# A change to a kernel

A Trainium2 kernel in Tile. Each change is traced through the code before it is run; then its result is given, and at the end why.

## The inputs

From the reference program:

~~~python
kernel_name = 'mk_conv_seq_d1_conv_nchw512_3e84c6'
def setup_inputs(seed: int = 0):
    np.random.seed(seed)
    _w = jnp.asarray
    def _rec_inputs():
        import jax
        import jax.numpy as jnp
        _gk = jax.random.key(seed)
        x = -0.0001732 + 1 * jax.random.normal(jax.random.fold_in(_gk, 1), (4, 512, 48, 48), jnp.float32)
        return x
    x = _rec_inputs()
    def _L0_conv_setup():
        import math
        import jax, jax.numpy as jnp
        import numpy as np
        EPS = 1e-05
        NUM_GROUPS = 32
        def _group_norm(x, scale, bias):
            b, c, h, w = x.shape
            xr = x.reshape(b, NUM_GROUPS, c // NUM_GROUPS, h, w)
            mean = xr.mean(axis=(2, 3, 4), keepdims=True)
            var = xr.var(axis=(2, 3, 4), keepdims=True)
            xn = ((xr - mean) * jax.lax.rsqrt(var + EPS)).reshape(b, c, h, w)
            return xn * scale[None, :, None, None] + bias[None, :, None, None]
        key = jax.random.key(seed)
        ks = jax.random.split(key, 4)
        B, C, H, W = (4, 512, 48, 48)
        return {'x': jax.random.normal(ks[0], (B, C, H, W), dtype=jnp.float32), 'gn_scale': jnp.ones((C,), dtype=jnp.float32), 'gn_bias': jnp.zeros((C,), dtype=jnp.float32), 'qkv_w': jax.random.normal(ks[1], (3 * C, C), dtype=jnp.float32) * (1.0 / math.sqrt(C)), 'qkv_b': jnp.zeros((3 * C,), dtype=jnp.float32), 'proj_w': jax.random.normal(ks[2], (C, C), dtype=jnp.float32) * (1.0 / math.sqrt(C)), 'proj_b': jnp.zeros((C,), dtype=jnp.float32), 'num_heads': 8}
    _L0_conv_all = _L0_conv_setup()
    _L0_conv_in = {k: v for k, v in _L0_conv_all.items() if k in ('gn_scale', 'gn_bias', 'qkv_w', 'qkv_b', 'proj_w', 'proj_b', )}
    del _L0_conv_all
    return {
        "x": x,
        "L0_conv_gn_scale": _L0_conv_in["gn_scale"],
        "L0_conv_gn_bias": _L0_conv_in["gn_bias"],
        "L0_conv_qkv_w": _L0_conv_in["qkv_w"],
        "L0_conv_qkv_b": _L0_conv_in["qkv_b"],
        "L0_conv_proj_w": _L0_conv_in["proj_w"],
        "L0_conv_proj_b": _L0_conv_in["proj_b"],
    }
~~~

## The kernel

This version passes the check below. Parts that the changes do not touch are left out, as marked.

~~~python
import math
from collections import deque
from contextlib import ExitStack
import numpy as np
import concourse.bass as bass
import concourse.tile as tile
from concourse import mybir
from concourse._compat import with_exitstack
from concourse.masks import make_identity
F32 = mybir.dt.float32
F32R = mybir.dt.float32r
F16 = mybir.dt.float16
I32 = mybir.dt.int32
AF = mybir.ActivationFunctionType
ALU = mybir.AluOpType
AX = mybir.AxisListType
PSUM = bass.MemoryType.PSUM
DRAM = bass.MemoryType.DRAM
B, C, T = 4, 512, 48 * 48
HEADS, D = 8, 64
GROUP = C // 32
EPS = 1e-5
P = 128
NC = C // P
NPAIR = HEADS // 2
NG = B * NPAIR
NT = T // P
SCALE = float(np.float16(1.0 / math.sqrt(math.sqrt(D))))
BURST = 3
BEHIND = 2
LAG = 2
GTB = 384
GNB = T // GTB
GTPB = GTB // P
QB = 512
QBLOCKS = [(o, min(QB, T - o)) for o in range(0, T, QB)]
NQ = len(QBLOCKS)
SUM_MIN, SUM_MAX = 256.0, 60000.0
IDLE = {"sync": 62, "scalar": 27, "gpsimd": 64, "tensor": 190}
# ... lines 40 to 51 left out
):
    nc = tc.nc
    const = ctx.enter_context(tc.tile_pool(name="const", bufs=1))
    xpool = ctx.enter_context(tc.tile_pool(name="xpool", bufs=2))
    blkp = ctx.enter_context(tc.tile_pool(name="blkp", bufs=2))
    apool = ctx.enter_context(tc.tile_pool(name="apool", bufs=5))
    ppool = ctx.enter_context(tc.tile_pool(name="ppool", bufs=4))
    work = ctx.enter_context(tc.tile_pool(name="work", bufs=2))
    ps_s = ctx.enter_context(tc.tile_pool(name="ps_s", bufs=2, space=PSUM))
    ps_av = ctx.enter_context(tc.tile_pool(name="ps_av", bufs=1, space=PSUM))
    ps_m = ctx.enter_context(tc.tile_pool(name="ps_m", bufs=2, space=PSUM))
    ps_w = ctx.enter_context(tc.tile_pool(name="ps_w", bufs=1, space=PSUM))
    def load_x(b):
        chunks = []
        for c in range(NC):
            t = xpool.tile([P, T], F32, tag=f"x{c}", name=f"x_{b}_{c}")
            for h in range(2):
                cols = bass.ts(h, T // 2)
                nc.sync.dma_start(t[:, cols], x[b, bass.ts(c, P), cols])
            chunks.append(t)
        return chunks
    xs = {0: load_x(0)}
    gsc = const.tile([P, NC], F32, name="gsc")
    gbi = const.tile([P, NC], F32, name="gbi")
    bqkv = const.tile([P, 3 * NC], F32, name="bqkv")
    bproj = const.tile([P, NC], F32, name="bproj")
    wqkv = const.tile([P, NC, 3 * C], F32, name="wqkv")
    wproj = const.tile([P, NC, C], F32, name="wproj")
# ... lines 80 to 83 left out
    for part in (1, 0, 2):
# ... lines 85 to 89 left out
    ident = const.tile([P, P], F16, name="ident")
    make_identity(nc, ident)
    gmat = const.tile([P, P // GROUP, GROUP], F32, name="gmat")
# ... lines 93 to 104 left out
    mhalf = const.tile([P, NC], F32, name="mhalf")
    nc.gpsimd.memset(mhalf, -0.5)
    bqk = const.tile([P, 2 * NC], F32, name="bqk")
    nc.vector.tensor_scalar(bqk, bqkv[:, : 2 * NC], SCALE, None, ALU.mult)
    kq = []
    for s in range(2):
        ke = const.tile([P, T], F16, name=f"ke{s}")
        ko = const.tile([P, T], F16, name=f"ko{s}")
        qe = const.tile([P, T], F16, name=f"qe{s}")
        qo = const.tile([P, T], F16, name=f"qo{s}")
        vv = const.tile([P, NT, 2, D + 1], F16, name=f"vv{s}")
# ... lines 116 to 121 left out
    sums = []
    for s in range(2):
        t = const.tile([P, GTB], F32, name=f"sums{s}")
# ... lines 125 to 127 left out
    def norm_items(b):
        mv = work.tile([P, NC, 2], F32, tag="mv", name=f"mv_{b}")
        items = []
        def chunk(c):
            st = work.tile([P, GNB, 6], F32, tag="st", name=f"st_{b}_{c}")
            for j in range(GNB):
                nc.vector.bn_stats(st[:, j, :], xs[b][c][:, bass.ts(j, GTB)])
            nc.vector.bn_aggr(mv[:, c, :], st.rearrange("p j s -> p (j s)"))
        def finish():
            pm = ps_w.tile([P, NC], F32, tag="pw", name=f"gmean_{b}")
            nc.tensor.matmul(pm, gmat2, mv[:, :, 0], start=True, stop=True)
            mean = work.tile([P, NC], F32, tag="gmean", name=f"mean_{b}")
            nc.vector.tensor_copy(mean, pm)
            dev = work.tile([P, NC], F32, tag="gdev", name=f"dev_{b}")
            nc.vector.tensor_tensor(dev, mv[:, :, 0], mean, ALU.subtract)
            dev2 = work.tile([P, NC], F32, tag="gdev2", name=f"dev2_{b}")
            nc.vector.tensor_tensor(dev2, dev, dev, ALU.mult)
            var = work.tile([P, NC], F32, tag="gvar", name=f"var_{b}")
            nc.vector.tensor_tensor(var, mv[:, :, 1], dev2, ALU.add)
            pv = ps_w.tile([P, NC], F32, tag="pw", name=f"gvar_{b}")
            nc.tensor.matmul(pv, gmat2, var, start=True, stop=True)
            veps = work.tile([P, NC], F32, tag="veps", name=f"veps_{b}")
            nc.vector.tensor_scalar(veps, pv, EPS, None, ALU.add)
            rstd = work.tile([P, NC], F32, tag="rstd", name=f"rstd_{b}")
            nc.gpsimd.tensor_tensor(rstd, veps, mhalf, ALU.pow)
            ga = work.tile([P, NC], F32, tag="ga", name=f"ga_{b}")
            nc.vector.tensor_tensor(ga, rstd, gsc, ALU.mult)
            mga = work.tile([P, NC], F32, tag="mga", name=f"mga_{b}")
            nc.vector.tensor_tensor(mga, mean, ga, ALU.mult)
            gb = work.tile([P, NC], F32, tag="gb", name=f"gb_{b}")
# ... lines 158 to 163 left out
    def pair_items(g):
        b, pr = divmod(g, NPAIR)
        ke, ko, qe, qo, vv = kq[g % 2]
        hn, pw = {}, {}
        items = []
        def load_hn(key, j):
            t = blkp.tile([P, NC, GTB], F32, tag="blk", name=f"hn_{g}_{key}")
# ... lines 171 to 181 left out
        def mm(part, key, c, name):
            if c == 0:
                pw[name] = ps_w.tile([P, GTB], F32, tag="pw", name=f"{name}_{g}")
            o = part * C + pr * P
            nc.tensor.matmul(
                pw[name],
                wqkv[:, c, o : o + P],
                hn[key][:, c, :],
                start=(c == 0),
                stop=(c == NC - 1),
            )
        def project(part, key, name, done):
            for c in range(NC):
                def one(c=c):
                    mm(part, key, c, name)
                    if c == NC - 1:
                        done(pw[name])
                items.append((0.64, one))
        def put_qk(part, j, even, odd):
            def done(ps):
                col = part * NPAIR + pr
                for lo, t in ((0, even), (D, odd)):
                    nc.scalar.activation(
                        t[lo : lo + D, bass.ts(j, GTB)],
                        ps[lo : lo + D, :],
                        AF.Identity,
                        bias=bqk[lo : lo + D, col : col + 1],
                        scale=SCALE,
                    )
            return done
        def put_v(j):
            def done(ps):
                vt = work.tile([P, GTB], F16, tag="vt", name=f"vt_{g}_{j}")
                col = 2 * NPAIR + pr
                nc.scalar.activation(vt, ps, AF.Identity, bias=bqkv[:, col : col + 1])
                pt = ps_w.tile([P, GTPB, 2, D], F16, tag="pw", name=f"vtr_{g}_{j}")
                for i in range(GTPB):
                    nc.tensor.transpose(
                        pt[:, i, :, :].rearrange("p h d -> p (h d)"),
                        vt[:, bass.ts(i, P)],
                        ident,
                    )
                nc.vector.tensor_copy(vv[:, bass.ts(j, GTPB), :, 0:D], pt)
            return done
        def max_tile(j, i, s, mx):
            t0 = (j * GTPB + i) * P
            for h, (q, k) in enumerate(((qe, ke), (qo, ko))):
                lo = h * D
                pm = ps_m.tile([P, GTB], F32, tag="pm", name=f"pm_{g}_{j}_{i}_{s}_{h}")
# ... lines 231 to 238 left out
        def put_max(j, mx):
            nm = work.tile([P, 2, GTPB], F32, tag="nm", name=f"nm_{g}_{j}")
            nc.vector.tensor_reduce(nm, mx, AX.X, ALU.max, negate=True)
            hl = work.tile([P, 2, GTPB, 2], F16, tag="hl", name=f"hl_{g}_{j}")
            nc.vector.tensor_copy(hl[:, :, :, 0], nm)
            nc.vector.tensor_tensor(hl[:, :, :, 1], nm, hl[:, :, :, 0], ALU.subtract)
            pt = ps_w.tile([P, GTB], F32, tag="pw", name=f"mt_{g}_{j}")
# ... lines 246 to 258 left out
        for j in range(GNB):
# ... lines 260 to 263 left out
            def new_mx(j=j, mx=mx):
                mx[0] = work.tile([P, 2, GTPB, GNB], F32, tag="mx", name=f"mx_{g}_{j}")
# ... lines 266 to 275 left out
    def proj_items(b, j):
        cols = bass.ts(j, GTB)
        at, pw = {}, {}
        def load():
            at[0] = blkp.tile([P, NC, GTB], F32, tag="blk", name=f"a32_{b}_{j}")
            for c in range(NC):
                nc.gpsimd.tensor_copy(at[0][:, c, :], atts[b * NPAIR + c][:, cols])
        def one(o, c):
            if c == 0:
                pw[o] = ps_w.tile([P, GTB], F32, tag="pw", name=f"pr_{b}_{j}_{o}")
            nc.tensor.matmul(
                pw[o],
                wproj[:, c, bass.ts(o, P)],
                at[0][:, c, :],
                start=(c == 0),
                stop=(c == NC - 1),
            )
            if c == NC - 1:
                xt = xs[b][o][:, cols]
                nc.vector.scalar_tensor_tensor(
                    xt, pw[o], bproj[:, o : o + 1], xt, ALU.add, ALU.add
                )
                nc.sync.dma_start(out[b, bass.ts(o, P), cols], xt)
        items = [(0.0, load)]
        for o in range(NC):
            for c in range(NC):
                items.append((0.64, lambda o=o, c=c: one(o, c)))
        return items
    def attend(g, items):
        ke, ko, qe, qo, vv = kq[g % 2]
        heads = ((ke, qe, D + 2), (ko, qo, P))
        att = apool.tile([P, T], F16, tag="att", name=f"att_{g}")
        atts[g] = att
        steps = [(j, h, s) for j in range(GNB) for h in range(2) for s in range(NT // 2)]
        total = sum(w for w, _ in items) or 1.0
        done, nxt = 0.0, 0
        pt, av, avs = {}, {}, {}
        def scores(k):
            j, h, s = steps[k]
            kk, qq, rows = heads[h]
            ps = ps_s.tile([P, 2, 512], F32, tag="ps", name=f"ps_{g}_{k}")
            for i in range(2):
                nc.tensor.matmul(
                    ps[:, i, :GTB],
                    kk[0:rows, bass.ts(2 * s + i, P)],
                    qq[0:rows, bass.ts(j, GTB)],
                    start=True,
                    stop=True,
                )
            pt[k] = ppool.tile([P, 2, GTB], F16, tag="p", name=f"p_{g}_{k}")
            nc.scalar.activation(pt[k], ps[:, :, :GTB], AF.Exp)
        def values(k):
            j, h, s = steps[k]
            if s == 0:
                av[0] = ps_av.tile([D + 1, GTB], F32, tag="av", name=f"av_{g}_{j}_{h}")
            for i in range(2):
                nc.tensor.matmul(
                    av[0],
                    vv[:, 2 * s + i, h, :],
                    pt[k][:, i, :],
                    start=(s == 0 and i == 0),
                    stop=(s == NT // 2 - 1 and i == 1),
                )
            del pt[k]
            if s < NT // 2 - 1:
                return
            if h == 0:
                avs[j] = work.tile([P, GTB], F32, tag="avs", bufs=3, name=f"avs_{g}_{j}")
# ... lines 344 to 349 left out
            inv = work.tile([P, GTB], F32, tag="inv", name=f"inv_{g}_{j}")
            nc.vector.reciprocal(inv[0:97, :], sm[0:97, :])
            for jj in (j - 1, j):
                r = 64 * (jj % 2)
                ib = work.tile([P, GTB], F32, tag="ib", name=f"ib_{g}_{jj}")
# ... lines 355 to 358 left out
                )
        n = len(steps)
        for k in range(n + LAG):
            if k < n:
                scores(k)
            share = total * (k + 1) / (n - 4)
            while nxt < len(items) and done <= share:
                w, run = items[nxt]
                run()
                done += w
                nxt += 1
            if k >= LAG:
                values(k - LAG)
        while nxt < len(items):
            items[nxt][1]()
            nxt += 1
    def merged(items, at_block):
        found = []
        for it in items:
            if it[0] == "block":
                found += at_block(it[1])
            else:
                found.append(it)
        return found
    nothing = lambda j: []
    for _, run in norm_items(0) + merged(pair_items(0), nothing):
        run()
    last = B * NPAIR - 1
    for g in range(last + 1):
        b, pr = divmod(g, NPAIR)
        items = []
        if pr == 1 and b + 1 < B:
            xs[b + 1] = load_x(b + 1)
        if pr == 2 and b + 1 < B:
            items += norm_items(b + 1)
        if g < last:
            at_block = nothing
            if pr == 0 and b > 0:
# ... lines 397 to 415 left out
):
    nc = tc.nc
    RES = NC
    const = ctx.enter_context(tc.tile_pool(name="const", bufs=1))
    xpool = ctx.enter_context(tc.tile_pool(name="xpool", bufs=1))
    qkp = ctx.enter_context(tc.tile_pool(name="qkp", bufs=3))
    vpool = ctx.enter_context(tc.tile_pool(name="vpool", bufs=1))
    apool = ctx.enter_context(tc.tile_pool(name="apool", bufs=2 * NPAIR - 1))
    ppool = ctx.enter_context(tc.tile_pool(name="ppool", bufs=3))
    work = ctx.enter_context(tc.tile_pool(name="work", bufs=2))
    small = ctx.enter_context(tc.tile_pool(name="small", bufs=2))
    dram = ctx.enter_context(tc.tile_pool(name="dram", bufs=4, space=DRAM))
    ps_s = ctx.enter_context(tc.tile_pool(name="ps_s", bufs=3, space=PSUM))
    ps_av = ctx.enter_context(tc.tile_pool(name="ps_av", bufs=1, space=PSUM))
    ps_w = ctx.enter_context(tc.tile_pool(name="ps_w", bufs=1, space=PSUM))
    hn = {}
    SPARE = {(1, 2): lambda c: ("res", RES), (1, 3): lambda c: (f"a32_{c}", 1)}
    def load_x(b, j, c, engine):
        o, n = QBLOCKS[j]
        name = f"x_{b}_{c}_{j}"
        if (b, j) in SPARE:
            tag, bufs = SPARE[b, j](c)
            t = work.tile([P, n], F32, tag=tag, bufs=bufs, name=name)
        else:
            t = xpool.tile([P, n], F32, tag=f"x{c}_{j}", name=name)
        engine.dma_start(t, x[b, bass.ts(c, P), o : o + n])
        hn[b, c, j] = t
    def load_block(b, j):
        for c in range(NC):
            load_x(b, j, c, nc.sync)
    gsc = const.tile([P, NC], F32, name="gsc")
    gbi = const.tile([P, NC], F32, name="gbi")
    bqkv = const.tile([P, 3 * NC], F32, name="bqkv")
    bproj = const.tile([P, NC], F32, name="bproj")
    wqkv = const.tile([P, NC, 3 * C], F32, name="wqkv")
# ... lines 451 to 453 left out
    nc.gpsimd.dma_start(bproj, proj_b)
    def load_w(part, cols, engine):
        cols = slice(part * C + cols.start, part * C + cols.stop)
        engine.dma_start(
            wqkv[:, :, cols], qkv_wT[:, cols].rearrange("(c p) o -> p c o", p=P)
        )
    for c in range(NC):
        for j in range(NQ):
            load_x(0, j, c, nc.scalar if c == 0 and j % 2 else nc.sync)
        if c == 0:
            load_w(1, slice(0, P), nc.scalar)
            load_w(0, slice(0, P), nc.scalar)
    load_w(1, slice(P, C), nc.sync)
    load_w(0, slice(P, C), nc.sync)
    load_w(2, slice(0, C), nc.sync)
    bv = const.tile([P, C], F32, name="bv")
    brow = dram.tile([1, C], F32, tag="brow", bufs=1, name="brow")
    nc.sync.dma_start(
        brow.rearrange("a (n p) -> a n p", p=P),
        qkv_b[:, 2 * NC :].rearrange("p n -> n p").unsqueeze(0),
    )
    nc.sync.dma_start(bv, brow.to_broadcast((P, C)))
    whi = const.tile([P, NC, C], F32R, name="whi")
    wlo = const.tile([P, NC, C], F32R, name="wlo")
    wproj = {}
    def load_wproj(c):
        wproj[c] = work.tile([P, C], F32, tag="res", bufs=RES, name=f"wproj_{c}")
        nc.sync.dma_start(wproj[c], proj_wT[bass.ts(c, P), :])
    def split_wproj(c):
        w = wproj.pop(c)
        nc.vector.tensor_copy(whi[:, c, :], w)
        nc.vector.tensor_tensor(
            wlo[:, c, :], w, whi[:, c, :].bitcast(F32), ALU.subtract
        )
    mhalf = const.tile([P, 2], F32, name="mhalf")
    nc.gpsimd.memset(mhalf, -0.5)
    ones = const.tile([P, 1], F32, name="ones")
    nc.gpsimd.memset(ones, 1.0)
    ones16 = const.tile([P, D], F16, name="ones16")
    nc.gpsimd.memset(ones16, 1.0)
    share = const.tile([P, P // GROUP, GROUP], F32, name="share")
# ... lines 495 to 505 left out
    fine = const.tile([P, 2 * QB // P], F32, name="fine")
    nc.gpsimd.memset(fine, 1.0)
    alone = [True]
    def chain_bank(name):
        if alone[0]:
            return ps_s.tile([P, 2, QB], F32, tag="ps", name=name)[:, 0, :]
        return ps_w.tile([P, QB], F32, tag="pw", name=name)
    def small_bank(name):
        return ps_w.tile([P, QB], F32, tag="pw", name=name)
    stat, coef, ab = {}, {}, {}
    ALL = range(NC)
    SQ = 32
    NGROUP = SQ // GROUP
    moments = const.tile([P, 3, SQ], F32, name="moments")
    nc.gpsimd.memset(moments, 1.0)
    def stats(b, j, c):
        if b not in stat:
            stat[b] = small.tile([P, NC, NQ, 6], F32, tag="st", bufs=1, name=f"st_{b}")
        nc.vector.bn_stats(stat[b][:, c, j, :], hn[b, c, j])
    def aggregate(b, chunks=ALL):
        for c in chunks:
            nc.vector.bn_aggr(
                moments[:, 1:, c], stat[b][:, c].rearrange("p j s -> p (j s)")
            )
    def small_tile(n, tag):
        return small.tile([P, n], F32, tag=tag, bufs=1, name=tag)
    def group_scale(b, chunks=ALL):
# ... lines 533 to 539 left out
        veps = small_tile(NGROUP, "veps")
        nc.vector.tensor_scalar(veps, grouped[:, :, 1], EPS, None, ALU.add)
        rstd = small_tile(NGROUP, "rstd")
        nc.gpsimd.tensor_tensor(rstd, veps, mhalf, ALU.pow)
        both = small_tile(SQ * 2, "both").rearrange("p (s c) -> p s c", s=2)
        spread = both.rearrange("p s (g j) -> p s g j", g=NGROUP)
        nc.vector.tensor_copy(
            spread[:, 0], grouped[:, :, 0:1].to_broadcast((P, NGROUP, GROUP))
        )
        coef[b, chunks[0]] = both, spread, rstd
    def coefficients(b, chunks=ALL):
        both, spread, rstd = coef.pop((b, chunks[0]))
        nc.vector.tensor_copy(
            spread[:, 1], rstd.unsqueeze(2).to_broadcast((P, NGROUP, GROUP))
        )
        cols = small_tile(SQ * 2, "cols").rearrange("p (s c) -> p s c", s=2)
        nc.vector.transpose(cols, both)
        cs = slice(chunks[0], chunks[-1] + 1)
        ga, mga, gb = (
            small.tile([P, NC], F32, tag=f"{n}{chunks[0] % 2}", name=f"{n}_{b}")[:, cs]
# ... lines 560 to 566 left out
    def scale_bias(c, tag, col, mg):
        ga, gb = (small_tile(1, f"{n}_{tag}") for n in ("ga", "gb"))
        nc.vector.tensor_tensor(ga, col, gsc[:, c : c + 1], ALU.mult)
        nc.vector.tensor_scalar(gb, col, mg, gbi[:, c : c + 1], ALU.mult, ALU.add)
        ab[0, c] = ga, gb
    def shifted(c, tag, mean):
        mg = small_tile(1, f"mg_{tag}")
        nc.vector.scalar_tensor_tensor(
            mg, mean, -1.0, gsc[:, c : c + 1], ALU.mult, ALU.mult
        )
        return mg
    def by_scalar(t, scale, bias):
        nc.scalar.activation(t, t, AF.Identity, bias=bias, scale=scale)
    def by_vector(t, scale, bias):
        nc.vector.tensor_scalar(t, t, scale, bias, ALU.mult, ALU.add)
    def first_group(meanwhile):
        c = 0
# ... lines 584 to 586 left out
        pv = ps_s.tile([P, 2, QB], F32, tag="ps", name="first_vars")[:, 0, 0:1]
        dev, dev2, veps, rstd = (
            small_tile(1, f"first_{n}") for n in ("dev", "dev2", "veps", "rstd")
        )
        nc.tensor.matmul(pm, by, mean, start=True, stop=True)
        nc.tensor.matmul(pv, by, var, start=True, stop=False)
        nc.vector.tensor_tensor(dev, mean, pm, ALU.subtract)
        nc.vector.tensor_tensor(dev2, dev, dev, ALU.mult)
        nc.tensor.matmul(pv, by, dev2, start=False, stop=True)
        mg = shifted(c, "a", pm)
        small_first, then = hn[0, c, NQ - 1], hn[0, c, 0]
        by_scalar(small_first, gsc[:, c : c + 1], mg)
        by_scalar(then, gsc[:, c : c + 1], mg)
        nc.vector.tensor_scalar(veps, pv, EPS, None, ALU.add)
        nc.gpsimd.tensor_tensor(rstd, veps, mhalf[:, 0:1], ALU.pow)
        meanwhile()
# ... lines 603 to 605 left out
        for j in range(1, NQ - 1):
            by_scalar(hn[0, c, j], *ab[0, c])
    def next_group(c):
        tag = "ab"[c % 2]
        def by_group(t):
            return t.rearrange("p (g j) -> p g j", g=NGROUP)
        def to_channels(t):
            return t.unsqueeze(2).to_broadcast((P, NGROUP, GROUP))
        aggregate(0, (c,))
        turned = small_tile(SQ * 3, "turned")
# ... lines 616 to 619 left out
        veps, rstd = small_tile(NGROUP, "veps"), small_tile(NGROUP, "rstd")
        nc.vector.tensor_scalar(veps, grouped[:, :, 1], EPS, None, ALU.add)
        nc.gpsimd.tensor_tensor(rstd, veps, mhalf, ALU.pow)
        means, mean_cols = small_tile(SQ, "means"), small_tile(SQ, "mean_cols")
        nc.vector.tensor_copy(by_group(means), to_channels(grouped[:, :, 0]))
        nc.vector.transpose(mean_cols, means)
        mg = shifted(c, tag, mean_cols[:, c : c + 1])
        first = hn[0, c, NQ - 1]
        by_scalar(first, gsc[:, c : c + 1], mg)
        scales, cols = small_tile(SQ, "scales"), small_tile(SQ, "cols")
        nc.vector.tensor_copy(by_group(scales), to_channels(rstd))
        nc.vector.transpose(cols, scales)
        by_scalar(first, cols[:, c : c + 1], gbi[:, c : c + 1])
        scale_bias(c, tag, cols[:, c : c + 1], mg)
        for j in range(NQ - 1):
            by_scalar(hn[0, c, j], *ab[0, c])
    def norm(b, j, c):
        t = hn[b, c, j]
        ga, gb = ab[b, c]
        nc.vector.tensor_scalar(t, t, ga, gb, ALU.mult, ALU.add)
    def piece(us, run, first=False, last=False, when=None):
        return [us, run, first, last, when, 0, NG]
    def chain_pieces(us, one, steps):
        def run(chunks):
            for c in chunks:
                one(c)
        return [
            piece(us * len(chunks), lambda chunks=chunks: run(chunks), i == 0, last)
            for i, chunks in enumerate(steps)
            for last in (i == len(steps) - 1,)
        ]
    idle_left = dict(IDLE)
    def idle_once(*engines):
        for engine in engines:
            if idle_left[engine] > 0:
                idle_left[engine] -= 1
                getattr(nc, engine).nop("place", nofuse=True)
    HALVES = (range(NC // 2), range(NC // 2, NC))
    WHOLE = (range(NC),)
    qk = {}
    def qk_steps(g, part, j, bank=None):
# ... lines 661 to 663 left out
        def one(c):
            if g not in qk:
                qk[g] = [
                    qkp.tile([P, T], F16, tag=a, name=f"{a}_{g}") for a in ("q", "k")
                ]
            if c == 0 and bank is None:
                pw[0] = chain_bank(f"pqk_{g}_{part}_{j}")
            w0 = part * C + pr * P
            for lo in (0, D):
                nc.tensor.matmul(
                    pw[0][lo : lo + D, :n],
                    wqkv[:, c, w0 + lo : w0 + lo + D],
                    hn[b, c, j],
                    start=(c == 0),
                    stop=(c == NC - 1),
                )
                idle_once("tensor")
            def evacuate():
                col = part * NPAIR + pr
                nc.vector.tensor_scalar(
                    qk[g][part][:, o : o + n],
                    pw[0][:, :n],
                    bqkv[:, col : col + 1],
                    SCALE,
                    ALU.add,
                    ALU.mult,
                )
            if bank is not None:
                return evacuate
            if c == NC - 1:
                evacuate()
        return one
    def qk_chain(g, part, j):
        n = QBLOCKS[j][1]
        steps = qk_steps(g, part, j)
        return chain_pieces(n / 600.0, steps, HALVES if n == QB else WHOLE)
    vv = {}
    def v_chain(b, half, i):
        cols = bass.ts(half, C // 2)
        pw = {}
        def one(a):
            if a == 0:
                if i == 0:
                    vv[b, half] = vpool.tile(
                        [P, NT, C // 2], F16, tag=f"v{half}", name=f"v{half}_{b}"
                    )
                pw[0] = chain_bank(f"pv_{b}_{half}_{i}").rearrange(
                    "p (a n) -> p a n", a=2
                )
            at = (i + a) * P % QB
            for c in range(NC):
                for lo in (0, D):
                    nc.tensor.matmul(
                        pw[0][lo : lo + D, a, :],
                        hn[b, c, i * P // QB][:, at + lo : at + lo + D],
                        wqkv[:, c, 2 * C + half * C // 2 :][:, : C // 2],
                        start=(c == 0),
                        stop=(c == NC - 1),
                    )
            if a == 1:
                nc.vector.tensor_tensor(
                    vv[b, half][:, i : i + 2, :],
                    pw[0],
                    bv[:, cols].unsqueeze(1).to_broadcast((P, 2, C // 2)),
                    ALU.add,
                )
        return chain_pieces(1.72, one, (range(1), range(1, 2)))
# ... lines 731 to 740 left out
    def rows_of(dram_tensor, b, j, chunks):
        o, n = QBLOCKS[j]
        found = dram_tensor[b, chunks[0] * P : (chunks[-1] + 1) * P, o : o + n]
        return found.rearrange("(m p) n -> p m n", p=P)
    def residual(b, j, chunks):
        n = QBLOCKS[j][1]
        if in_two(b, j):
            tag = f"x{chunks[0]}_{(j - NQ + 2) % 3}"
            xt = xpool.tile([P, QB], F32, tag=tag, name=f"r_{b}_{j}_{chunks[0]}")
        else:
            xt = work.tile(
                [P, QB], F32, tag="res", bufs=RES, name=f"r_{b}_{j}_{chunks[0]}"
            )
        xt = xt.rearrange("p (m n) -> p m n", n=n)
        nc.sync.dma_start(xt, rows_of(x, b, j, chunks))
        res[b, j, chunks[0]] = xt
    def in_two(b, j):
        return b == B - 1 and j >= NQ - 3
    def left_over(b, j):
        return b == B - 1 and j >= NQ - 2
    divided = [-1]
    def beside_exps():
        return range(NC - 1 if divided[0] == now[0] else NC // 2, NC)
    EARLY = range(2)
    def att32(b, j, pairs=range(NC), beside=None):
        o, n = QBLOCKS[j]
        for c in pairs:
            if left_over(b, j):
                t = xpool.tile([P, n], F32R, tag=f"x{c}_{j}", name=f"a32_{b}_{j}_{c}")
            elif in_two(b, j) and c in EARLY:
                t = xpool.tile(
                    [P, n], F32R, tag=f"x{2 * c + 1}_1", name=f"a32_{b}_{j}_{c}"
                )
            else:
                t = work.tile(
# ... lines 776 to 781 left out
            else:
                nc.scalar.copy(at32[b, j, c], source)
    def proj_chain(b, j, m, ps, pairs=range(NC)):
        n = QBLOCKS[j][1]
        steps = [(c, w) for c in pairs for w in (whi, wlo)]
        for i, (c, w) in enumerate(steps):
            nc.tensor.matmul(
                ps[:, :n],
                w[:, c, bass.ts(m, P)],
                at32[b, j, c],
                start=(i == 0),
                stop=(i == len(steps) - 1),
            )
    FIRST, LAST = range(NC - 1), range(NC - 1, NC)
    def proj_run(b, j, chunks, pairs=range(NC), bank=None):
        n = QBLOCKS[j][1]
        if bank is None:
            bank = chain_bank(f"pr_{b}_{j}_{chunks[0]}")
        places = [bank[:, i * n : (i + 1) * n] for i in range(len(chunks))]
        for m, ps in zip(chunks, places):
            proj_chain(b, j, m, ps, pairs)
        xt = res[b, j, chunks[0]]
        def evacuate():
            if pairs == LAST:
                ps = bank[:, : len(chunks) * n].rearrange("p (m n) -> p m n", n=n)
                nc.vector.tensor_tensor(xt, ps, xt, ALU.add)
            else:
                for i, m in enumerate(chunks):
                    bias = bproj[:, m : m + 1]
                    nc.vector.scalar_tensor_tensor(
                        xt[:, i], places[i], bias, xt[:, i], ALU.add, ALU.add
                    )
        def store(engine=nc.sync):
            engine.dma_start(rows_of(out, b, j, chunks), xt)
        return evacuate, store
    def proj_piece(b, j, chunks, pairs=range(NC), ahead=None):
        def run():
            evacuate, store = proj_run(b, j, chunks, pairs)
            evacuate()
            if pairs == LAST:
                finished.add((j, chunks[0]))
            if pairs != FIRST:
                loads.append((now[0] + 1, store))
            if ahead is not None:
                loads.append((now[0] + 1, ahead))
        return piece(QB / 290.0 * len(pairs) / NC, run, True, True)
    def proj_pieces(b, j):
        def ahead(k):
            if k < len(proj_list) and not in_two(b, proj_list[k][0]):
                residual(b, *proj_list[k])
        def begin():
            if in_two(b, j):
                att32(b, j, LAST)
            elif (b, j) == (B - 1, 0):
                att32(b, j, range(len(EARLY), NC))
            else:
                att32(b, j)
            if j == 0:
                ahead(0)
                ahead(1)
# ... lines 842 to 848 left out
    nothing = const.tile([1, 1], I32, name="nothing")
    nc.gpsimd.memset(nothing, 0)
    def expect_end(*engines):
        taken = nc.values_load(
            nothing[0:1, 0:1],
            engines=engines,
            min_val=0,
            max_val=1,
            skip_runtime_bounds_check_because="it is a constant",
        )
        tc.mark_branch_hint_location("fallback", taken, engines)
    open_sums = set()
    av, acc, pts, avx, sums, rowd, ibs = {}, {}, {}, {}, {}, {}, {}
    stream = []
    for g in range(NG):
        for j, (o, n) in enumerate(QBLOCKS):
            count = NT * n // QB // BURST
            stream += [(g, j, k, k == count - 1) for k in range(count)]
    per_pair = len(stream) // NG
    per_batch = per_pair * NPAIR
    def scores(u, ahead_of_last=None):
        g, j, k, _ = u
        o, n = QBLOCKS[j]
        per = QB // n
        qt, kt = qk[g]
        pt = ppool.tile([P, BURST, 2, QB], F16, tag="p", name=f"p_{g}_{j}_{k}")
        for r in range(BURST):
            if r == BURST - 1 and ahead_of_last:
                ahead_of_last()
            ps = ps_s.tile([P, 2, QB], F32, tag="ps", name=f"ps_{g}_{j}_{k}_{r}")
            for a in range(per):
                i = (k * BURST + r) * per + a
                for h in range(2):
                    rows = slice(h * D, (h + 1) * D)
                    nc.tensor.matmul(
                        ps[:, h, a * n : (a + 1) * n],
                        kt[rows, bass.ts(i, P)],
                        qt[rows, o : o + n],
                        start=True,
                        stop=True,
                    )
            nc.scalar.activation(pt[:, r], ps, AF.Exp)
        pts[u] = pt
    def values(u):
        g, j, k, last = u
        b, pr = divmod(g, NPAIR)
        o, n = QBLOCKS[j]
        per = QB // n
        pt = pts.pop(u)
        if k == 0:
            if j == 0:
                atts[g] = apool.tile([P, T], F16, tag="att", name=f"att_{g}")
            av[0] = ps_av.tile([P, QB], F32, tag="av", name=f"av_{g}_{j}")
        for r in range(BURST):
            for a in range(per):
                i = (k * BURST + r) * per + a
                for h in range(2):
                    lo = h * D
                    nc.tensor.matmul(
                        av[0][lo : lo + D, :n],
                        vv[b, pr // 2][:, i, pr % 2 * P + lo : pr % 2 * P + lo + D],
                        pt[:, r, h, a * n : (a + 1) * n],
                        start=(i == 0),
                        stop=(i == NT - 1),
                    )
        if last and u is not stream[-1]:
            avx[g, j] = work.tile([P, QB], F32, tag="avx", name=f"avx_{g}_{j}")
            nc.vector.tensor_copy(avx[g, j][:, :n], av[0][:, :n])
    joins = deque()
    def add(u):
        g, j, k, last = u
        pt = pts[u]
        if k == 0:
            acc[g, j] = [pt]
            return
        if j >= NQ - 2 and g == NG - 1 and (last or j == NQ - 1):
            acc[g, j].append(pt)
            return
        before = acc[g, j][0]
        if k == 1:
            acc[g, j] = [
                work.tile(
                    [P, BURST, 2, QB], F16, tag="acc", bufs=1, name=f"acc_{g}_{j}"
                )
            ]
        t = acc[g, j][0]
        nc.vector.tensor_tensor(t, before, pt, ALU.add)
        if last:
            acc[g, j] = [t[:, :1]]
            def join(r):
                nc.vector.tensor_tensor(t[:, 0], t[:, 0], t[:, r], ALU.add)
            for r in range(1, BURST - 1):
                join(r)
            joins.append(lambda: join(BURST - 1))
    def add_up(g, j, bank=None, more=False):
        o, n = QBLOCKS[j]
        per = QB // n
        sl = bank
        if bank is None:
            sl = ps_av.tile([P, QB], F32, tag="av", name=f"sl_{g}_{j}")
# ... lines 949 to 954 left out
        for i, (t, r, a) in enumerate(steps):
            for h in range(2):
                lo = h * D
                nc.tensor.matmul(
                    sl[lo : lo + D, :n],
                    ones16,
                    t[:, r, h, a * n : (a + 1) * n],
                    start=(i == 0 and (g, j) not in open_sums),
                    stop=(i == len(steps) - 1 and not more),
                )
        if more:
            acc[g, j] = []
            open_sums.add((g, j))
        return sl
    def rows(g, j, sl):
        o, n = QBLOCKS[j]
        sx = work.tile([P, QB], F32, tag="rows", name=f"slx_{g}_{j}")
        nc.vector.tensor_copy(sx[:, :n], sl[:, :n])
        sm = small.tile([P, 2, QB // P], F32, tag="sums", name=f"sums_{g}_{j}")
        for h in range(2):
            nc.sync.dma_start(sm[:, h, : n // P], sx[h * D : h * D + 1, :n])
        sums[g, j] = sm
        return sx
    def divide_here(g, j, source, products, engine):
        o, n = QBLOCKS[j]
        inv = work.tile([P, QB], F32, tag="rows", name=f"inv_{g}_{j}")
        nc.vector.reciprocal(inv[:, :n], source[:, :n])
        engine.tensor_tensor(
            atts[g][:, o : o + n], products[:, :n], inv[:, :n], ALU.mult
        )
    def check_sums(g, j):
        n = QBLOCKS[j][1]
        sm = sums[g, j][:, :, : n // P]
        ok = fine.rearrange("p (h i) -> p h i", h=2)[:, :, : n // P]
        for op, limit in ((ALU.is_ge, SUM_MIN), (ALU.is_le, SUM_MAX)):
            t = small.tile([P, 2, QB // P], F32, tag="in", name=f"in_{g}_{j}")
            t = t[:, :, : n // P]
            nc.gpsimd.tensor_scalar(t, sm, limit, None, op)
            nc.gpsimd.tensor_tensor(ok, ok, t, ALU.mult)
    def invert(g, j):
        n = QBLOCKS[j][1]
        per = n // P
        inv = small.tile([P, 2, QB // P], F32, tag="inv", name=f"inv_{g}_{j}")
        nc.vector.reciprocal(inv[:, :, :per], sums[g, j][:, :, :per])
        row = dram.tile([2, QB], F32, tag="row", name=f"row_{g}_{j}")
        nc.sync.dma_start(
            row[:, :n].rearrange("h (p i) -> p h i", i=per), inv[:, :, :per]
        )
        rowd[g, j] = row
    def spread(g, j):
        n = QBLOCKS[j][1]
        row = rowd.pop((g, j))
        ib = work.tile([P, QB], F32, tag="rows", name=f"ib_{g}_{j}")
        for h in range(2):
            nc.sync.dma_start(
                ib[h * D : (h + 1) * D, :n], row[h : h + 1, :n].to_broadcast((D, n))
            )
        ibs[g, j] = ib
    def divide(g, j):
        divided[0] = now[0]
        o, n = QBLOCKS[j]
        nc.gpsimd.tensor_tensor(
            atts[g][:, o : o + n],
            avx.pop((g, j))[:, :n],
            ibs.pop((g, j))[:, :n],
            ALU.mult,
        )
    beside = []
    def put(pieces, after=0, need=NG):
        for p in pieces:
            p[5], p[6] = after, need
        beside.extend(pieces)
    def put_run(run, *args, when=None, after=0):
        put([piece(0.05, lambda: run(*args), when=when)], after)
    def reload(b, j):
        def run():
            load_block(b, j)
            n = now[0] + 3
            for c in range(NC):
                tasks.append((n, 0.65, lambda c=c: stats(b, j, c)))
            if j == NQ - 1:
                tasks.append((n, 0.65, lambda: aggregate(b)))
                power = lambda: group_scale(b)
                powers.add(power)
                tasks.append((n, 1.2, power))
                tasks.append((n, 0.9, lambda: coefficients(b)))
                for jj in range(NQ):
                    for c in range(NC):
                        run = lambda jj=jj, c=c: normalize(b, jj, c)
                        tasks.append((n, 0.55, run))
        loads.append((now[0] + 1, run))
    def normalize(b, j, c):
        norm(b, j, c)
        normed[b, j, c] = now[0]
    def do_tasks(room):
        while tasks and tasks[0][0] <= now[0] and room > 0:
            if tasks[0][2] in powers and copies_next():
                break
            _, us, run = tasks.popleft()
            run()
            room -= us
    powers = set()
    def copies_next():
        return any(p[0] == 0.0 and p[5] <= now[0] for p in beside[:2])
    def put_qk(g, part, blocks=range(NQ)):
        for j in blocks:
            put(qk_chain(g, part, j), (g - 2) * per_pair - 1, g)
    def put_v(b, half, tiles=range(0, NT, 2)):
        for i in tiles:
            g = b * NPAIR + 2 * half
            pieces = v_chain(b, half, i)
            last = (b, i * P // QB, NC - 1)
            if half == 0:
                pieces[0][4] = lambda last=last: normed.get(last, now[0]) < now[0]
            put(pieces, (g - 2) * per_pair + 1, g)
    ends = [i for i, u in enumerate(stream) if u[3]]
    projs = {(b, j): proj_pieces(b, j) for b in range(B) for j in range(NQ)}
    def ready(b, j):
        if b < B - 1:
            return BEHIND + 6
        return BEHIND + (4 if j == NQ - 3 else 5)
    def put_convert(b, j):
        end = ends[((b + 1) * NPAIR - 1) * NQ + j]
        put(projs[b, j][0], end + ready(b, j))
    def put_proj(b, j, ahead=None):
        end = ends[((b + 1) * NPAIR - 1) * NQ + j]
        for p in projs[b, j][1]:
            if ahead:
                put_run(*ahead.pop(0))
            put([p], end + ready(b, j) + 1)
    def put_first(b, j, ahead):
        for jj, chunks in proj_list:
            if jj == j:
                if ahead:
                    put_run(*ahead.pop(0))
                put([proj_piece(b, j, chunks, FIRST)])
    for b in range(B):
# ... lines 1092 to 1107 left out
        tiles = {j: range(o // P, (o + n) // P, 2) for j, (o, n) in enumerate(QBLOCKS)}
        for j in early:
            put_v(b, 1, tiles[j])
        if b == B - 1:
# ... lines 1112 to 1115 left out
            THIRD = range(len(EARLY), NC - 1)
# ... lines 1117 to 1124 left out
            ]
            ahead.append((att32, b, NQ - 2, THIRD))
            for j in range(NQ):
                put_proj(old, j, ahead)
# ... lines 1129 to 1161 left out
            put_proj(old, NQ - 1)
        put_qk(g + 4, 1)
        put_qk(g + 4, 0)
        put_qk(g + 5, 1)
        put_qk(g + 5, 0)
    busy = ppool.tile([P, 2, QB], F16, tag="p", name="busy")
    nc.vector.memset(busy[:, 0, :], 1.0)
    def keep_busy(count, idle):
        for _ in range(count):
            nc.tensor.matmul(
                idle, busy[:, 0, :P], busy[:, 0, :], start=True, stop=True
            )
    keep_busy(16, ps_av.tile([P, QB], F32, tag="av", name="idle"))
    for j in range(NQ):
        stats(0, j, 0)
    aggregate(0, (0,))
    def meanwhile():
        keep_busy(4, ps_av.tile([P, QB], F32, tag="av", name="idle_again"))
        stats(0, 0, 1)
    first_group(meanwhile)
    eight = [(1, j) for j in (NQ - 1, *range(NQ - 1))] + [(0, j) for j in range(8 - NQ)]
    banks = [
        t[:, i, :]
        for k in range(3)
        for t in (ps_s.tile([P, 2, QB], F32, tag="ps", name=f"ps_{k}"),)
        for i in range(2)
    ]
    banks.append(ps_av.tile([P, QB], F32, tag="av", name="first_av"))
    banks.append(small_bank("first_w"))
    chains = [qk_steps(0, *a, bank) for a, bank in zip(eight, banks)]
    for c in range(NC):
        if c + 1 < NC:
            for j in range(NQ):
                if (j, c) != (0, 0):
                    stats(0, j, c + 1)
            next_group(c + 1)
        for i, chain in enumerate(chains):
            evacuate = chain(c)
            if c == NC - 1 and i % 2 == 1:
                before()
                evacuate()
            before = evacuate
    for j in range(8 - NQ, NQ):
        for p in qk_chain(0, 0, j):
            p[1]()
    for i in range(0, NT, 2):
        for p in v_chain(0, 0, i):
            p[1]()
    alone[0] = False
    credit = [0.0]
    kinds = mybir.EngineType
    def issue():
        us, run = beside.pop(0)[:2]
        run()
        credit[0] -= us
    def fill(n):
        idle = beside and beside[0][4] and not beside[0][4]()
        if ended(n - 1):
            room = 1.1 if idle else 0.0
        elif ended(n - BEHIND - 1) or ended(n - BEHIND - 2):
            room = 1.1 if idle else 0.5
        else:
            room = 2.4 if idle else 1.1
        do_tasks(room)
        rate, work = 0.0, 0.0
        for us, _, _, _, _, _, need in beside:
            work += us
            left = min(need * per_pair, len(stream) - 4) - n
            rate = max(rate, work / max(left, 1))
        credit[0] = min(credit[0] + rate, 4.0)
        closed = False
        while beside:
            us, _, first, last, when, after, _ = beside[0]
            if after > n or (first and closed) or (when and not when()):
                break
            if us > 0.1 and credit[0] < (0.0 if first and last else us / 2):
                break
            issue()
            closed = closed or last
    def wanted(g):
        while any(p[6] <= g for p in beside):
            while loads:
                loads.popleft()[1]()
            while tasks:
                tasks.popleft()[2]()
            issue()
            credit[0] = max(credit[0], 0.0)
    ended = lambda n: 0 <= n < len(stream) and stream[n][3]
    end = len(stream)
    soon = ends[-3:-1]
    def block_at(n):
        return stream[n][:2] if ended(n) and n not in soon else None
    def load_due(n):
        while loads and loads[0][0] <= n:
            loads.popleft()[1]()
    for n in range(end):
# ... lines 1258 to 1263 left out
        inside = n - BEHIND == soon[1]
        scores(stream[n], (lambda: values(stream[n - BEHIND])) if inside else None)
        if summed:
            rows(*summed, add_up(*summed))
            load_due(n)
        if inside:
            expect_end(kinds.DVE)
        if n > 0:
            add(stream[n - 1])
        filled = summed or n - BEHIND - 1 in soon
        if filled:
# ... lines 1275 to 1288 left out
        if n - BEHIND in soon:
            g, j = stream[n - BEHIND][:2]
            sx = rows(g, j, add_up(g, j))
            if n - BEHIND == soon[1]:
                divide_here(g, j, sx, avx[g, j], nc.gpsimd)
# ... lines 1294 to 1306 left out
    def last_banks(name):
        return ps_s.tile([P, 2, QB], F32, tag="ps", name=name)
# ... lines 1309 to 1312 left out
    add_up(g, j, sl, more=True)
    add(stream[-1])
    expect_end(kinds.PE)
    values(stream[-1])
    add_up(g, j, sl)
    ahead, todo = todo[: len(beside)], todo[len(beside) :]
    assert len(todo) == NC + 2 and len(ahead) in (1, 2)
    def last_run(k, bank=None):
        return proj_run(b, *k, LAST, bank)
    def beyond(k, name, tag):
        bank = chain_bank(name)
        _, store = last_run(k, bank)
        t = xpool.tile([P, QB], F32, tag=tag, name=f"beyond_{name}")
        xt = res[b, k[0], k[1][0]].rearrange("p m n -> p (m n)")
        def copy():
            nc.scalar.copy(t, bank)
        def finish():
            nc.gpsimd.tensor_tensor(xt, t, xt, ALU.add)
            return store
        return copy, finish
    expect_end(kinds.SP)
    inv = work.tile([P, QB], F32, tag="rows", name=f"inv_{g}_{j}")[:, :n]
# ... lines 1335 to 1342 left out
    for i, k in enumerate(todo[:NC]):
        if i % 2 == 0:
            banks = last_banks(f"rest_{i}")
        ends_of.append(last_run(k, banks[:, i % 2, :]))
    expect_end(kinds.Activation)
    att32(b, j, LAST)
    if len(ahead) > 1:
        copy, later = beyond(ahead[1], "ahead_1", "x1_3")
        copy()
    every = fine.shape[1] + n
    fines = work.tile([P, QB], F32, tag="rows", name="fines")[:, :every]
    nc.gpsimd.tensor_scalar(fines[:, :n], inv, 1.0 / SUM_MAX, None, ALU.is_ge)
    ok = work.tile([P, QB], F32, tag="avx", name="ok")[:, :n]
    nc.gpsimd.tensor_scalar(ok, inv, 1.0 / SUM_MIN, None, ALU.is_le)
    nc.gpsimd.tensor_tensor(fines[:, :n], fines[:, :n], ok, ALU.mult)
    nc.gpsimd.tensor_copy(fines[:, n:], fine)
    if len(ahead) > 1:
        store_ahead = later()
    last_av = ps_av.tile([P, QB], F32, tag="av", name="last_av")
    for k, bank in zip(todo[NC:], (held[:, 1, :], last_av)):
        ends_of.append(last_run(k, bank))
    good = small.tile([P, 1], F32, tag="good", bufs=1, name="good")
    pf = small_bank("count")[:1, :1]
    for i, (evacuate, store) in enumerate(ends_of):
        evacuate()
        store(nc.scalar if i % 2 else nc.sync)
        if i == NC:
            nc.vector.tensor_reduce(good, fines, AX.X, ALU.add)
            nc.tensor.matmul(pf, good, ones, start=True, stop=True)
    if len(ahead) > 1:
        store_ahead()
    nc.vector.tensor_scalar(flag, pf, P * every - 0.5, None, ALU.is_lt)
@with_exitstack
def group_norm_attention(ctx: ExitStack, tc: tile.TileContext, *args):
    nc = tc.nc
    keep = ctx.enter_context(tc.tile_pool(name="keep", bufs=1))
    flag = keep.tile([1, 1], I32, name="flag")
    kinds = mybir.EngineType
    engines = {kinds.PE, kinds.DVE, kinds.Pool, kinds.SP, kinds.Activation}
    with tc.manual_schedule(engines=engines):
# ... lines 1383 to 1399 left out
):
    import concourse.bacc as bacc
    from concourse.bass_utils import run_bass_kernel_spmd
    def columns(v):
        return np.ascontiguousarray(np.asarray(v).reshape(-1, P).T)
# ... lines 1405 to 1414 left out
    args = [
        nc.dram_tensor(n, a.shape, mybir.dt.from_np(a.dtype), kind="ExternalInput").ap()
        for n, a in arrays.items()
    ]
    out = nc.dram_tensor("out_dram", (B, C, T), F32, kind="ExternalOutput").ap()
# ... lines 1420 to 1424 left out
~~~

## The check

Each version is built for the chip and then run in the instruction-level simulator with its race detector on. The run must end, and the outputs must be finite and agree with the reference within bounds. A version can fail by a data race, a semaphore race, a deadlock, NaN or inf, wrong values, a read of memory that it has not written, or a refusal by the build. The simulator fills memory that was never written with NaN and refuses most reads of bytes that still belong to an earlier tile. Tile gives a tile its slot at its first write; tiles of one tag take their slots in the order in which the code first writes them, while other ready work may be reordered; a deadlock over slots is found when the kernel is built.

## Change 1, to the kernel above

~~~diff
--- before.py
+++ after.py
@@ -1204,7 +1204,47 @@
     for j in range(8 - NQ, NQ):
         for p in qk_chain(0, 0, j):
             p[1]()
-    for i in range(0, NT, 2):
+    def v_row(half_bank, b, half, i, part, first, last):
+        rows = slice(part * D, (part + 1) * D)
+        bankv = half_bank.rearrange("p (a n) -> p a n", a=2)
+        out = []
+        for a in range(2):
+            at = (i + a) * P % QB
+            for c in range(NC):
+                out.append((bankv[:, a, :], hn[b, c, i * P // QB][rows, at : at + P],
+                    wqkv[rows, c, 2 * C + half * C // 2 :][:, : C // 2],
+                    first and a == 0 and c == 0, last and a == 1 and c == NC - 1))
+        return out
+    MODE = 1
+    for i in range(0, NT - 2, 4):
+        slot = ps_s.tile([P, 2, QB], F32, tag="ps", name=f"vp_{i}")
+        if i == 0:
+            vv[0, 0] = vpool.tile([P, NT, C // 2], F16, tag="v0", name="v0_0")
+        prev = None
+        for step in range(2):
+            la = v_row(slot[:, 0, :], 0, 0, i, step, step == 0, step == 1)
+            lb = v_row(slot[:, 1, :], 0, 0, i + 2, 1 - step, step == 0, step == 1)
+            got = []
+            for xa, xb in zip(la, lb):
+                for o_, w_, m_, st, sp in (xa, xb):
+                    mm = nc.tensor.matmul(o_, w_, m_, start=st, stop=sp).ins
+                    if step == 1 and len(got) < 2:
+                        for pi in prev:
+                            tc.add_manual_dep(mm, pi.name, mybir.DependencyInfo(mybir.DependencyClass.Sync, mybir.DependencyReason.DATA), reason="row swap")
+                    got.append(mm)
+            if step == 0:
+                prev = got[-2:]
+                firsts = None
+            elif MODE:
+                pass
+        for q in range(2):
+            nc.vector.tensor_tensor(
+                    vv[0, 0][:, i + 2 * q : i + 2 * q + 2, :],
+                    slot[:, q, :].rearrange("p (a n) -> p a n", a=2),
+                    bv[:, 0 : C // 2].unsqueeze(1).to_broadcast((P, 2, C // 2)),
+                    ALU.add,
+                )
+    for i in range(NT - 2, NT, 2):
         for p in v_chain(0, 0, i):
             p[1]()
     alone[0] = False
~~~

### Trace

1. The diff has one hunk, in the prologue of the second kernel function, while `alone[0]` is still True.
- `v_row` is new. It lists 8 matmuls per call, each with output `bankv[:, a, :]` ([128, 256] fp32), stationary `hn[b, c, i*P//QB][rows, at:at+P]` ([64, 128] fp32) and moving `wqkv[rows, c, 2*C:][:, :256]` ([64, 256] fp32). The contraction is split into partitions 0-63 and 64-127.
- The new loop `range(0, NT - 2, 4)` takes one `ps_s` tile (tag `ps`, [128, 2, 512] fp32, two banks) per trip. It allocates `vv[0, 0]` (tag `v0`) at i = 0.
- `tc.add_manual_dep` adds Sync edges from the first two matmuls of step 1 to the last two of step 0.
- Two VectorE adds per trip read `slot[:, q, :]` and `bv` and write `vv[0, 0]`.
- The old `v_chain` loop shrinks to i = 16.

2. Are all 18 token tiles covered? NT = 2304/128 = 18, so i = 0, 4, 8, 12. Each trip writes `vv[0, 0][:, i + 2*q : i + 2*q + 2, :]` for q = 0, 1, giving tiles 0-3, 4-7, 8-11 and 12-15. `range(NT - 2, NT, 2)` gives i = 16, tiles 16-17. `v_chain` allocates only `if i == 0`, so at i = 16 it writes the tile that the new loop allocated. `values` then finds all 18 tiles written under one name.

3. Indices into `hn`.
- i = 0, `la`: block 0, `at` = 0 and 128. `lb` with i + 2 = 2: block 256//512 = 0, `at` = 256 and 384, ending at column 512.
- i = 4: block 1 for both, same offsets.
- i = 12: block 1536//512 = 3; i + 2 = 14 gives 1792//512 = 3, `at` = 1792 % 512 = 256 and 384.

Blocks 0-3 are 512 wide, and the 256-wide block 4 stays with `v_chain`. The moving columns are 1024-1279, as in `v_chain` for half 0. `hn[0, c, j]` is normalised in place by `first_group` and `next_group` earlier in the code, and `wqkv` part 2 comes from `load_w(2, slice(0, C), nc.sync)`. Tile tracks both reads.

4. Operand legality. Both SBUF operands start at the same partition, 0 or 64, and the output starts at PSUM partition 0 with 128 partitions and 256 columns inside one bank. That makes tile positions (0, 0) and (64, 0), which agree with the start partitions. The adds take one PSUM input and one SBUF input, with shapes [128, 2, 256] on both sides and an fp16 SBUF output, which VectorE allows.

5. PSUM space and slots. Tag `ps` has `bufs=3` and the new tile has the tag's existing size, so nothing grows. Each slot is released after its two adds, which wait only on that trip's matmuls and on `bv`. `v0` has one slot and this is its first tile. No slot cycle forms.

6. Accumulation flags in bank 0 of a trip. Step 0, part 0, issues a = 0 with c = 0..3, then a = 1 with c = 0..3. Only `first and a == 0 and c == 0` has start. The Trainium skill, PSUM — Partial Sum Buffer, states that a first matmul clears the written-bits of its whole bank on the quadrants it writes, and that a later matmul overwrites where the bit is clear and adds where it is set.
- The start matmul covers 128 partitions, so it clears all 512 columns, writes 0-255 and sets those bits.
- a = 0, c = 1..3 add.
- a = 1, c = 0 has no start, finds columns 256-511 clear and overwrites, whatever the slot held. c = 1..3 add.
- Step 1, part 1: all bits are set, so all 8 add.

Each column range receives 4 chunks × 2 parts, the full 512 channels. This is the page's idiom of one start per bank with disjoint columns.

7. Bank 1 has its own start: `lb` at step 0 also gets `first` True, with part `1 - step` = 1. Its clear touches only bank 1, so bank 0's open sums survive the interleaving. Step 1 adds part 0. The sums equal those of `v_chain` up to fp32 summation order.

8. Does a = 1, c = 0 run after the start matmul? The kernel entry shows `tc.manual_schedule`, and both write the same bank from row tile 0. The Trainium skill, TensorE: Matmul & The Clock Gate, states that matmuls start and end in program order. The body under `manual_schedule` is left out (group_norm_attention), so the scheduling mode is taken only as printed.

9. Row tiles against banks. The PSUM page warns that two writes from different row tiles into one bank at once collide, and that software must synchronise them. The issue order, as (bank, row start), is:
- step 0: (0, 0), (1, 64), repeated 8 times;
- step 1: (0, 64), (1, 0), repeated 8 times.

Inside a step each bank sees one row tile only. The swap is the hazard: bank 0 goes from row 0 to row 64 and bank 1 from 64 to 0.

10. Do the manual edges cover the swap? `prev = got[-2:]` holds the last bank 0 and last bank 1 matmuls of step 0. `len(got) < 2` is tested before `got.append(mm)`, so it holds for exactly the first `xa` and first `xb` of step 1. Each gets a `DependencyClass.Sync` edge to both, with the waiting instruction first and the earlier name second. The earlier step 0 matmuls end before those two, and the later step 1 matmuls start after the two that wait, by the order of step 8. The edges point backwards in program order, so they form no cycle. The semaphores are Tile's own.

11. Neighbours across trips. Trip i = 4 begins with (bank 0, row 0) in a new tile, just after (bank 1, row 0) of the previous tile, which is a different live tile and so a different bank. A reused slot is handed over only after its release, which depends on the adds, which wait for that tile's matmuls. The same holds for the `qk_chain` tiles before the loop and the full-row `v_chain` tile after it.

12. VectorE reads. The add for q = 0 reads bank 0 after its last writer, the 15th matmul of step 1; the 16th writes bank 1 only. The removed `v_chain` calls carried no explicit waits, and `v_chain` has no `idle_once`, so `idle_left` is unchanged. `MODE` and `firsts` do nothing.

13. Weighing. Coverage, indices, flags and slots close on printed lines. The riskiest new access is the row swap inside one bank, closed by `tc.add_manual_dep(mm, pi.name, ... DependencyClass.Sync ..., reason="row swap")`. The remaining doubts are whether the builder honours a same-engine Sync edge and accepts a matmul without start on fresh columns; no printed line shows a fault. A PSUM conflict would be the first failure if the edge were lost. The forecast is that the version passes.

Verdict before the run: it passes the check (chance of passing: 70 in 100).

### Result

The version failed with a data race.

~~~text
PsumBankConflict: PSUM bank conflict (core 0): PE WRITE(vp_0_513) and the earlier PE WRITE(vp_0_513) both use PSUM bank 0, partitions 0-31, and nothing orders them: the earlier instruction is PE instruction #138 and engine PE is only synchronized with PE instructions through #103. PSUM collision: two Tensor Engine matmuls from different row tiles (stationary operands at SBUF partitions 0 and 64, tiling mode 64x128) write the same PSUM bank quadrant (partitions 0-127 and 0-127) without ordering. The PE array runs different row tiles of one tiling mode concurrently; on trn2 this is NRT error 1004 (PSUM_COLLISION) at 4 or more fp32 columns per matmul and silently wrong sums at 1-2 columns.
Prior Instruction I-529 :  PE Matmult out=[dt.float32@vp_0_513_set+256:[[1024, 128], [1, 256]]] in=[dt.float32@wqkv_100_set+5632:[[6144, 64], [1, 256]], dt.float32@x_0_3_0_137_set+128:[[512, 64], [1, 128]]] start_tensor_calc=False stop_tensor_calc=False tile_size=(64, 128) tile_position=(0, 0) 
Current Instruction I-531 :  PE Matmult out=[dt.float32@vp_0_513_set:[[1024, 128], [1, 256]]] in=[dt.float32@wqkv_100_set+394240:[[6144, 64], [1, 256]], dt.float32@x_0_0_0_105_set+32768:[[512, 64], [1, 128]]] start_tensor_calc=False stop_tensor_calc=False tile_size=(64, 128) tile_position=(64, 0) 
~~~

## Trying a fix

The message sets prior I-529 against current I-531, both writing bank 0 of `vp_0`. I-529 is the last `xa` of step 0: a = 1, c = 3, `wqkv` offset 3*1536 + 1024 = 5632, row tile 0. I-531 is the first `xa` of step 1: a = 0, c = 0, offset 64*6144 + 1024 = 394240, row tile 64. I-529 is PE instruction #138, but PE is synchronized with itself only through #103. The `tc.add_manual_dep` lines therefore produced no completion wait; Tile left only queue order, and concurrent row tiles need more. The call `v_row(slot[:, 0, :], 0, 0, i, step, ...)` sets it off; the `1 - step` call repeats it in bank 1. A repair that keeps the row swap in one bank must put a real wait or an explicit drain at each swap. A VectorE evacuation between the steps supplies one for each bank in every trip.

~~~diff
--- before.py
+++ after.py
@@ -1205,5 +1205,5 @@
         for p in qk_chain(0, 0, j):
             p[1]()
-    def v_row(half_bank, b, half, i, part, first, last):
+    def v_row(half_bank, b, half, i, part):
         rows = slice(part * D, (part + 1) * D)
         bankv = half_bank.rearrange("p (a n) -> p a n", a=2)
@@ -1214,35 +1214,36 @@
                 out.append((bankv[:, a, :], hn[b, c, i * P // QB][rows, at : at + P],
                     wqkv[rows, c, 2 * C + half * C // 2 :][:, : C // 2],
-                    first and a == 0 and c == 0, last and a == 1 and c == NC - 1))
+                    c == 0, c == NC - 1))
         return out
-    MODE = 1
     for i in range(0, NT - 2, 4):
         slot = ps_s.tile([P, 2, QB], F32, tag="ps", name=f"vp_{i}")
         if i == 0:
             vv[0, 0] = vpool.tile([P, NT, C // 2], F16, tag="v0", name="v0_0")
-        prev = None
+        partial = []
         for step in range(2):
-            la = v_row(slot[:, 0, :], 0, 0, i, step, step == 0, step == 1)
-            lb = v_row(slot[:, 1, :], 0, 0, i + 2, 1 - step, step == 0, step == 1)
-            got = []
+            la = v_row(slot[:, 0, :], 0, 0, i, step)
+            lb = v_row(slot[:, 1, :], 0, 0, i + 2, 1 - step)
             for xa, xb in zip(la, lb):
                 for o_, w_, m_, st, sp in (xa, xb):
-                    mm = nc.tensor.matmul(o_, w_, m_, start=st, stop=sp).ins
-                    if step == 1 and len(got) < 2:
-                        for pi in prev:
-                            tc.add_manual_dep(mm, pi.name, mybir.DependencyInfo(mybir.DependencyClass.Sync, mybir.DependencyReason.DATA), reason="row swap")
-                    got.append(mm)
-            if step == 0:
-                prev = got[-2:]
-                firsts = None
-            elif MODE:
-                pass
-        for q in range(2):
-            nc.vector.tensor_tensor(
-                    vv[0, 0][:, i + 2 * q : i + 2 * q + 2, :],
-                    slot[:, q, :].rearrange("p (a n) -> p a n", a=2),
-                    bv[:, 0 : C // 2].unsqueeze(1).to_broadcast((P, 2, C // 2)),
-                    ALU.add,
-                )
+                    nc.tensor.matmul(o_, w_, m_, start=st, stop=sp)
+            for q in range(2):
+                bank = slot[:, q, :].rearrange("p (a n) -> p a n", a=2)
+                if step == 0:
+                    t = work.tile([P, QB], F32, tag="rows", name=f"vh_{i}_{q}")
+                    t = t.rearrange("p (a n) -> p a n", a=2)
+                    partial.append(t)
+                    nc.vector.tensor_tensor(
+                        t,
+                        bank,
+                        bv[:, 0 : C // 2].unsqueeze(1).to_broadcast((P, 2, C // 2)),
+                        ALU.add,
+                    )
+                else:
+                    nc.vector.tensor_tensor(
+                        vv[0, 0][:, i + 2 * q : i + 2 * q + 2, :],
+                        bank,
+                        partial[q],
+                        ALU.add,
+                    )
     for i in range(NT - 2, NT, 2):
         for p in v_chain(0, 0, i):
~~~

Each step 0 add waits for its bank's matmuls, and step 1's first write to that bank waits for the add, so PE is synchronized past the old row tile through VectorE. Each half of a bank is now a closed group, and its finished neighbour loses only written-bits. The partial sums stay fp32 in the two existing `rows` slots, so no space is added. A left-out use of that tag or another ordering fault hidden behind the first remains possible, but weighs little. Chance of passing: 86 in 100.

The patched version passed the check.

The pass confirms that PE now waits between the row tiles of each bank, in the simulator only, as the patched version was not run on a chip. The patch cures the fault and keeps both row tiles. It gives up summing the two contraction halves in PSUM: two more VectorE adds per trip evacuate step 0, and step 1 waits for them. The changed `start` and `stop` flags were not tested alone. No other printed place needs mending.

## Why change 1 failed

The Trainium skill, PSUM — Partial Sum Buffer, leaves it to software to synchronise different row tiles that write one bank. Queue order lets them overlap. Before the change, `v_chain` contracted over all 128 partitions, so its `lo` halves differed in output partitions, not in row tile. A chip is exposed too: an overlap at 256 columns raises the collision error; whether this pair overlaps in time is not run.

The trace in hindsight. Step 9 found the hazard; step 10 closed it wrongly: "Each gets a `DependencyClass.Sync` edge to both ... The semaphores are Tile's own." It checked which instructions received edges and assumed that an edge between two TensorE instructions becomes a wait on completion. No printed line between the two steps held the engine: no drain, no wait, no access by another engine. Step 8's program order could not stand in for one, and step 9's own list puts (bank 0, row 0) and (bank 0, row 64) two positions apart.

Step 13 admitted the doubt, "whether the builder honours a same-engine Sync edge", then rested a pass on unknown builder behaviour. It also named a PSUM conflict as the first failure if the edge were lost, which should have been the forecast. The coverage and indices of steps 2 and 3 hold, as does the count of edges in step 10.

To carry over. When matmuls from different row tiles of one tiling mode write the same PSUM bank quadrant, check that something forces completion between them, such as another engine's read of the bank that the next write waits for, or that each row tile has its own bank. A manual dependency between two TensorE matmuls does not count until it is known to emit a wait.
